# A change to a kernel

A Trainium2 kernel in raw Bass. Each change is traced through the code before it is run; then its result is given, and at the end why.

## The inputs

From the reference program:

~~~python
kernel_name = 'mk_prb_d1_jaxref_r4_78d7f6'
_drawn_inputs = setup_inputs
def setup_inputs(seed: int=0):
    np.random.seed(seed)
    _w = jnp.asarray
    def _L0_attn_setup():
        import jax, jax.numpy as jnp
        import numpy as np
        D_MODEL = 256
        D_STATE = 16
        D_CONV = 4
        EXPAND = 2
        D_INNER = D_MODEL * EXPAND
        B_SZ = 2
        SEQ = 1024
        key = jax.random.key(seed)
        ks = jax.random.split(key, 11)
        rn = lambda i, shape, scale=1.0: jax.random.normal(ks[i], shape, jnp.float32) * scale
        return {'x': rn(0, (B_SZ, SEQ, D_MODEL)), 'W_in': rn(1, (D_MODEL, D_INNER), D_MODEL ** (-0.5)), 'b_in': rn(2, (D_INNER,), 0.01), 'conv_w': rn(3, (D_INNER, 1, D_CONV), 0.1), 'conv_b': rn(4, (D_INNER,), 0.01), 'A': rn(5, (D_STATE, D_STATE), 0.1), 'Bp': rn(6, (D_STATE,)), 'Cp': rn(7, (D_STATE,)), 'Dp': rn(8, (1,)), 'W_out': rn(9, (D_INNER, D_MODEL), D_INNER ** (-0.5)), 'b_out': rn(10, (D_MODEL,), 0.01)}
    _L0_attn_in = _L0_attn_setup()
    def _L0_ffn_setup():
        import jax, jax.numpy as jnp
        import numpy as np
        NUM_HEADS = 16
        TOP_K = 2
        key = jax.random.key(seed)
        ks = jax.random.split(key, 5)
        B, S, D, E = (4, 512, 256, 8)
        scale = 0.02
        return {'x': jax.random.normal(ks[0], (B, S, D), dtype=jnp.float32), 'W_qkv': jax.random.normal(ks[1], (D, 3 * D), dtype=jnp.float32) * scale, 'b_qkv': jnp.zeros((3 * D,), dtype=jnp.float32), 'W_gate': jax.random.normal(ks[2], (D, E), dtype=jnp.float32) * scale, 'b_gate': jnp.zeros((E,), dtype=jnp.float32), 'W_experts': jax.random.normal(ks[3], (E, D, D), dtype=jnp.float32) * scale, 'b_experts': jnp.zeros((E, D), dtype=jnp.float32)}
    _L0_ffn_in = _L0_ffn_setup()
    _d = {'L0_attn_x': _L0_attn_in['x'], 'L0_attn_W_in': _L0_attn_in['W_in'], 'L0_attn_b_in': _L0_attn_in['b_in'], 'L0_attn_conv_w': _L0_attn_in['conv_w'], 'L0_attn_conv_b': _L0_attn_in['conv_b'], 'L0_attn_A': _L0_attn_in['A'], 'L0_attn_Bp': _L0_attn_in['Bp'], 'L0_attn_Cp': _L0_attn_in['Cp'], 'L0_attn_Dp': _L0_attn_in['Dp'], 'L0_attn_W_out': _L0_attn_in['W_out'], 'L0_attn_b_out': _L0_attn_in['b_out'], 'L0_ffn_W_qkv': _L0_ffn_in['W_qkv'], 'L0_ffn_b_qkv': _L0_ffn_in['b_qkv'], 'L0_ffn_W_gate': _L0_ffn_in['W_gate'], 'L0_ffn_b_gate': _L0_ffn_in['b_gate'], 'L0_ffn_W_experts': _L0_ffn_in['W_experts'], 'L0_ffn_b_experts': _L0_ffn_in['b_experts']}
    _x0 = _d['L0_attn_x']
    _d['L0_attn_x'] = jax.random.normal(jax.random.fold_in(jax.random.key(seed), 1), (8, 512, 256), dtype=_x0.dtype)
    del _x0
    return _d
def setup_inputs(seed=0):
    import zlib
    import numpy as np
    out = dict(_drawn_inputs(seed))
    spreads = {'L0_ffn_b_qkv': (0.0, 0.1),
     'L0_ffn_b_gate': (0.0, 0.273),
     'L0_ffn_b_experts': (0.0, 0.361)}
    factors = {'L0_attn_b_in': 8.0, 'L0_attn_b_out': 6.082, 'L0_ffn_W_qkv': 4.433}
    for name, (base, spread) in spreads.items():
        noise = np.random.default_rng([zlib.crc32(name.encode()), seed]).standard_normal(out[name].shape)
        drawn = base * np.exp(spread * noise) if base else spread * noise
        out[name] = jnp.asarray(drawn.astype(out[name].dtype))
    for name, factor in factors.items():
        out[name] = (out[name] * factor).astype(out[name].dtype)
    return out
~~~

## The kernel

This version passes the check below. Parts that the changes do not touch are left out, as marked.

~~~python
from collections import namedtuple
from contextlib import ExitStack
import concourse.bass as bass
from concourse import mybir
F32 = mybir.dt.float32
F32R = mybir.dt.float32r
ALU = mybir.AluOpType
ACT = mybir.ActivationFunctionType
AX = mybir.AxisListType
NB = 8
NG = 4 * NB
STEPS = 8 * NG
# ... lines 13 to 21 stand in the diff
COST = {"T": 0.45, "V": 0.75, "Q": 1.42, "Z": 2.1, "Y": 1.42, "C": 0.45, "M": 1.42, "O": 1.5, "G": 0.9, "B": 0.5,
        "X": 0.1, "P": 0.45}
LAST_READ = {"Y": 2, "X": 1}
ORDER = "T0 T1 Q0 Q1 V0 o2 V1 V2 V3 o3 Z0 Z1 Q2 Q3 Y0 Y1 Y2 Y3 M0 M1 C0 M2 O0 M3 O1 M4 M5 M6 M7 M8 M9 M10 M11 M12 M13 M14 M15"
START = {("T", 0): -16, ("T", 1): -16, ("Q", 0): -15, ("Q", 1): -14, ("V", 0): -13, ("V", 1): -12, ("V", 2): -11,
         ("V", 3): -10}
def plan():
# ... lines 29 to 31 left out
    for b in range(NB):
# ... lines 33 to 39 left out
        if b == 0:
            todo = todo[:12] + [("G", 0, 0)] + [("B", 0, d) for d in range(4)] + todo[12:]
# ... lines 42 to 44 left out
    def soonest(kind, b, i):
        if kind == "T":
# ... lines 47 to 50 left out
        if kind == "V":
            return after(("T", b, 1), 2)
        if kind == "Q":
            s = after(("T", b, 1), 2)
# ... lines 55 to 57 left out
        if kind == "B":
# ... lines 59 to 61 left out
        if kind == "Y":
            s = after(("Z", b, 1), 2) if i == 0 else after(("Y", b, i - 1), 3 if i % 2 == 0 else 2)
            if b == 0:
                s = max(s, after(("B", 0, 3), 2))
# ... lines 66 to 101 left out
    for t in range(FIRST, END):
        if t >= 8 and t % 8 == 0 and t <= STEPS:
            put("X", (t - 8) // 32, t // 8 - 1, t)
        g, late = divmod(t - LAG - 11, 8)
        if late == 0 and 0 <= g < NG:
            put("P", g // 4, g, t)
        if t < 0:
            for (kind, i), s in START.items():
                if s == t:
# ... lines 111 to 117 stand in the diff
            if k is None or min(free) > t:
                break
            kind, b, i = todo.pop(k)
            put(kind, b, i, t)
            spent -= COST[kind]
    assert not todo, todo
    assert all(step["Q", b, i] <= 32 * b + (16 if i > 1 else 0) - 3 for b in range(NB) for i in range(4))
    assert step["B", 0, 3] < LAG
# ... lines 126 to 133 left out
def gate_at(t, engine):
    for b in range(NB):
        first = UNIT["V", b, 3].step + 2
        for n, (name, on) in enumerate(GATE):
# ... lines 138 to 143 left out
def y_at(t, k):
    return [(u.b, u.i) for u in (AT[t - k] if t - k >= FIRST and t - k <= END else ()) if u.kind == "Y"]
def ln_first(b):
    return 32 * b - 26
def program(nc, x, wqk, bqk, wvg, bv, bg, win, bin_, cw, cwt, cb, A, AT_, Bp, Cp, Dp, wout, bout, wexp, bexp, out, kd, rd):
    ctx = ExitStack()
    with ctx:
        def sb(name, shape, dt=F32):
            return ctx.enter_context(nc.sbuf_tensor(name, shape, dt))
        def sem(name):
# ... lines 154 to 164 stand in the diff
        wqkl = sb("wqkl", [128, 2, 512], F32R)
        wvh = sb("wvh", [128, 2, 264], F32R)
        wvl = sb("wvl", [128, 2, 264], F32R)
        winh = sb("winh", [128, 2, 512], F32R)
        winl = sb("winl", [128, 2, 512], F32R)
# ... lines 170 to 186 left out
        th = sb("th", [128, 512])
        ot = sb("ot", [128, 512])
        ident = sb("ident", [128, 128])
        bgb = sb("bgb", [128, 8])
        be = sb("be", [28, 256], F32R)
# ... lines 192 to 202 stand in the diff
        mv = sb("mv", [128, 4, 2])
        rs = sb("rs", [128, 4])
        ve = sb("ve", [128, 4])
        mhalf = sb("mhalf", [128, 4])
        rc = sb("rc", [128, 16])
        at = sb("at", [128, 256])
        mt = sb("mt", [128, NM, 256])
        bq = sb("bq", [128, 4])
        cwc = sb("cwc", [128, 4, 4])
        G = sb("G", [128, 6, 4, 8])
# ... lines 213 to 221 stand in the diff
        V0 = th[0:16, :]
        kp = ys[0:1, :, :].rearrange("p a c -> p (a c)")[:, 0:768]
        Rraw = ys[:, :, :].rearrange("p a c -> p (a c)")[:, 0:640]
        onesf = ot[:, 0:1]
        xhn = xh[:, :].rearrange("p (a c) -> p a c", a=4)
# ... lines 227 to 233 left out
        s_st = [sem(f"stack_in{i}") for i in range(3)]
        s_mr = [sem(f"max_rows_in{i}") for i in range(3)]
        s_kd, s_rd, s_rr = sem("kd_out"), sem("rd_out"), sem("rraw_in")
        s_bt, s_srs = sem("bias_rows_in"), sem("step_rows_in")
        s_br, s_be = sem("bias_raw_in"), sem("be_in")
        s_out = sem("stored")
        s_S, s_ST, s_PV = sem("S_done"), sem("ST_done"), sem("PV_done")
        s_full = [sem(f"bank_full{i}") for i in range(3)]
        s_kx, s_kr = sem("krylov_mm"), sem("response_mm")
        s_free = [sem(f"bank_free{i}") for i in range(3)]
        s_hi = [sem(f"w_hi{i}") for i in range(8)]
        s_ex, s_mh, s_ot = sem("exp_done"), sem("max_hi"), sem("ot_copied")
# ... lines 246 to 248 left out
        s_lo = [sem(f"w_lo{i}") for i in range(8)]
        s_init = sem("vector_init")
        s_mx = sem("max_done")
        s_bn, s_ag, s_ve, s_xn = sem("bn_done"), sem("aggr_done"), sem("var_done"), sem("xn_done")
        s_cv, s_y, s_rc = sem("conv_taps"), sem("y_done"), sem("recip_done")
        s_kv, s_kp, s_Rl = sem("krylov_copied"), sem("kernel_row"), sem("R_lo")
        s_bw, s_bl = sem("bias_products"), sem("b_lo")
        s_id, s_pc, s_pad, s_rs = sem("identity"), sem("pool_consts"), sem("pads"), sem("rstd_done")
        s_hp, s_wr = sem("half_power"), sem("ranks")
        s_xl, s_yl, s_mt, s_ad = sem("x_lo"), sem("y_lo"), sem("mt_added"), sem("att_added")
        s_gate = {"DVE": sem("gate_vector"), "POOL": sem("gate_pool"), "ACT": sem("gate_scalar")}
        def kp_rows(w):
            return w.rearrange("(k p) n -> p k n", p=128)
# ... lines 262 to 273 stand in the diff
        ]
        small = [
            (am[:, 0, :], A), (am[:, 1, :], AT_), (V0[:, 0:1], Bp.rearrange("(p o) -> p o", o=1)),
            (cpc[:, :], Cp.rearrange("(p o) -> p o", o=1)), (dpc[:, :], Dp.rearrange("(p o) -> p o", o=1)),
            (bq[:, :], bqk), (bgb[:, :], bg), (cwc[:, :, :], cw),
        ]
        C_A, C_AT, C_BP, C_CP, C_DP, C_BQ, C_BG, C_CW = range(8)
        def full(kind, b, i):
            u = UNIT[kind, b, i]
            return s_full[u.bank], u.use
        def freed(kind, b, i):
            u = UNIT[kind, b, i]
            return s_free[u.bank], u.frees
        def bank_read(u):
            return (s_mc, u.item + 2) if u.kind in "MO" else (s_free[u.bank], u.frees)
# ... lines 289 to 297 stand in the diff
        @block.tensor
        def _(e):
            def three(P, pairs, start=True, stop=True):
                n, k, ins = 3 * len(pairs), 0, None
                for (lh, ll), (rh, rl) in pairs:
                    for u, v in ((lh, rh), (ll, rh), (lh, rl)):
                        ins = e.matmul(P, u, v, start=(start and k == 0), stop=(stop and k == n - 1))
                        k += 1
                return ins
            def unit(u):
                P, b, i = FB[u.bank], u.b, u.i
# ... lines 309 to 318 stand in the diff
                        ins = e.transpose(P[:, 128 * a:128 * a + 128], ot[:, 128 * a:128 * a + 128], ident[:, :])
                elif u.kind == "T":
                    if b == 0:
                        e.wait_ge(s_id, 2)
                    for a in range(4):
                        if i == 0:
                            e.wait_ge(s_xn, 4 * b + a + 1)
                        ins = e.transpose(P[:, 128 * a:128 * a + 128], xn[:, a, 128 * i:128 * i + 128], ident[:, :])
                elif u.kind == "V":
                    if i == 0:
                        e.wait_ge(*freed("T", b, 1))
                        if b == 0:
                            e.wait_ge(s_lo[W_VG], 1)
                    ts = slice(128 * i, 128 * i + 128)
                    ins = three(P[:, 0:264], [((xTh[:, f, ts], xTl[:, f, ts]), (wvh[:, f, :], wvl[:, f, :]))
                                              for f in range(2)])
                elif u.kind == "Q":
                    half, w = divmod(i, 2)
                    if i == 0:
                        e.wait_ge(*freed("T", b, 1))
                        if b == 0:
                            e.wait_ge(s_lo[W_QK], 1)
                    cs = slice(128 * (2 * w + half), 128 * (2 * w + half) + 128)
                    ins = three(P[:, :], [((wqkh[:, f, cs], wqkl[:, f, cs]), (xTh[:, f, :], xTl[:, f, :]))
                                          for f in range(2)])
                elif u.kind == "Z":
# ... lines 345 to 348 left out
                    fs = slice(128 * i, 128 * i + 128)
                    k = 0
                    for c, (lo, n, r) in enumerate(((0, 512, 128), (128, 384, 128), (256, 256, 128), (256, 256, 0))):
# ... lines 352 to 354 left out
                elif u.kind == "Y":
                    if i == 0:
                        e.wait_ge(*freed("Z", b, 1))
                        if b == 0:
                            e.wait_ge(s_lo[W_IN], 1)
                    ds = slice(128 * i, 128 * i + 128)
                    ins = three(P[:, :], [((winh[:, f, ds], winl[:, f, ds]), (zh[:, f, :], zl[:, f, :]))
                                          for f in range(2)])
                elif u.kind == "C":
                    e.wait_ge(*gate_done(b, "l"))
                    for a in range(4):
                        ins = e.transpose(P[0:28, 128 * a:128 * a + 128], F(cst[:, a, :]), ident[:, :])
                elif u.kind == "M":
                    a, e2 = i % 4, i // 4
                    if b == 0 and a == 0:
                        e.wait_ge(s_lo[W_E[e2]], 1)
                    ts, es = slice(128 * a, 128 * a + 128), slice(512 * e2, 512 * e2 + 512)
                    ins = three(P[:, :], [((xTh[:, f, ts], xTl[:, f, ts]), (weh[:, f, es], wel[:, f, es]))
                                          for f in range(2)])
                elif u.kind == "O":
                    half, a2 = divmod(i, 2)
                    if a2 == 0:
                        e.wait_ge(s_yl, 4 * b + 2 * half + 2)
                        if half == 0:
                            e.wait_ge(*freed("C", b, 0))
                            if b == 0:
                                e.wait_ge(s_be, 48)
                                e.wait_ge(s_lo[W_OUT], 4)
                    for a in (2 * a2, 2 * a2 + 1):
                        o = P[:, 256 * (a % 2):256 * (a % 2) + 256]
                        ts = slice(128 * a, 128 * a + 128)
# ... lines 386 to 390 left out
                elif u.kind == "G":
                    e.wait_ge(s_rr, 16)
                    e.wait_ge(s_pc, 2)
                    for c, (lo, n, r) in enumerate(((0, 512, 128), (128, 384, 128), (256, 256, 128), (384, 128, 128))):
                        ins = e.matmul(P[0:1, lo:lo + n], onesf, Rraw[:, r:r + n], start=(c == 0), stop=(c == 3))
                elif u.kind == "B":
                    if i == 0:
                        e.wait_ge(s_srs, 80)
                        e.wait_ge(s_bw, 1)
# ... lines 400 to 406 stand in the diff
                    e.wait_ge(s_pm0, 2)
                    e.wait_ge(s_c[C_BP], 16)
                else:
                    e.wait_ge(s_kv, 2 * s)
                ins = e.matmul(P[0:16, 0:m], pt, V0[:, 0:m], start=True, stop=True)
# ... lines 412 to 415 left out
            for t in range(FIRST, 0):
                for u in AT[t]:
                    unit(u)
                if -15 <= t < -6:
                    krylov(t + 15)
# ... lines 421 to 466 stand in the diff
        @block.scalar
        def _(e):
            def split(w):
                stg, src, hi, lo, sc = stages[w]
                e.wait_ge(s_w[w], 16)
                e.activation(hi, stg, ACT.Copy, scale=sc).then_inc(s_hi[w], 1)
            def mt_copy(item, P, scale=None):
                if item >= NM:
                    e.wait_ge(s_mt, item - NM + 1)
                if scale is None:
                    return e.copy(mt[:, item % NM, :], P)
                return e.activation(mt[:, item % NM, :], P, ACT.Copy, scale=scale)
            def unit(u):
                P, b, i = FB[u.bank], u.b, u.i
# ... lines 481 to 483 left out
                if u.kind == "T":
                    e.copy(xTh[:, i, :], P[:, :]).then_inc(s_xTh, 1)
                elif u.kind == "V":
                    if b >= 2 and i == 0:
                        e.wait_ge(s_PV, 16 * (b - 1))
                    e.copy(V[:, b % 2, i, :, 0:16], P[:, 0:256].rearrange("p (h d) -> p h d", h=16)).then_inc(s_V, 1)
                elif u.kind == "Q":
                    half, w = divmod(i, 2)
# ... lines 492 to 498 left out
                    e.activation(qkh[:, w, :], P[:, :], ACT.Identity, bias=bq[:, m:m + 1]).then_inc(s_qkh, 1)
                elif u.kind == "Z":
                    e.wait_ge(*full("Z", b, 0))
                    for f in range(2):
                        e.copy(zh[:, f, :], FB[UNIT["Z", b, f].bank][:, :]).then_inc(s_zh, 1)
                elif u.kind == "C":
                    if b:
                        e.wait_ge(*full("O", b - 1, 1))
# ... lines 507 to 517 left out
                elif u.kind == "B":
                    if i == 0:
                        e.wait_ge(s_lo[W_E0], 1)
                        e.wait_ge(s_lo[W_E1], 1)
                    e.copy(Bt[:, i, :], P[:, :]).then_inc(s_free[u.bank], 1)
            def tanh(b, d):
# ... lines 524 to 527 left out
                else:
                    e.wait_ge(*full("B", 0, 3))
                e.activation(th[:, :], ys[:, d % 2, :], ACT.Tanh, scale=0.5).then_inc(s_th, 1)
            def y_hi(b, d):
                e.wait_ge(s_y, 4 * b + d + 1)
                if d >= 2:
                    e.wait_ge(*full("O", b, 1))
                elif b:
                    e.wait_ge(*full("O", b - 1, 3))
                e.copy(yh[:, d % 2, :], th[:, :]).then_inc(s_yh, 1)
            def x_hi(b, a):
                e.wait_ge(s_xn, 4 * b + a + 1)
                if b and a == 0:
                    e.wait_ge(*full("Y", b - 1, 3))
                e.copy(xhn[:, a, :], xn[:, a, :]).then_inc(s_xh, 1)
            def max_hi(g):
                e.wait_ge(*full("X", g // 4, g))
                if g:
                    e.wait_ge(*max_rows(g - 1))
                e.copy(mh[:, :], FB[UNIT["X", g // 4, g].bank][0:16, 0:128]).then_inc(s_mh, 1)
            def before_steps(t):
# ... lines 549 to 561 left out
                elif t == -7:
                    split(W_IN)
                elif t == -5:
                    e.wait_ge(s_br, 48)
                    e.copy(bhi, braw).then_inc(s_bh, 1)
# ... lines 567 to 572 left out
                elif t == 4:
                    e.wait_ge(s_rr, 16)
                    e.copy(Rh[:, :], Rraw).then_inc(s_Rh, 1)
            e.dma_start(stages[W_QK][0], kp_rows(wqk)).then_inc(s_w[W_QK], 16)
            e.dma_start(stages[W_VG][0], kp_rows(wvg)).then_inc(s_w[W_VG], 16)
# ... lines 578 to 593 stand in the diff
                g, late = divmod(t - LAG - 9, 8)
                if late == 0 and 0 <= g < NG:
                    e.wait_ge(s_PV, 4 * g + 4)
                    if g:
                        e.wait_ge(*full("P", (g - 1) // 4, g - 1))
                    else:
                        e.wait_ge(*full("G", 0, 0))
                        e.wait_ge(s_kr, 1)
                    e.copy(ot[:, :], OB[:, :]).then_inc(s_ot, 1)
                for b, d in y_at(t, 3):
                    tanh(b, d)
                for b, d in y_at(t, 4):
# ... lines 606 to 609 left out
                for b, name in gate_at(t, "ACT"):
                    e.wait_ge(*gate_done(b, "s"))
                    e.activation(G[:, 1, :, :], G[:, 0, :, :], ACT.Exp).then_inc(s_gate["ACT"], 1)
                before_steps(t)
        @block.vector
        def _(e):
            def split(w):
                stg, src, hi, lo, sc = stages[w]
                e.wait_ge(s_hi[w], 1)
                if w == W_OUT:
                    for a in range(4):
                        e.scalar_tensor_tensor(out=lo[:, a, :], in0=stg[:, a, :], scalar=sc, in1=F(hi)[:, a, :],
                                               op0=ALU.mult, op1=ALU.subtract).then_inc(s_lo[w], 1)
                else:
                    e.tensor_tensor(lo, stg, F(hi), ALU.subtract).then_inc(s_lo[w], 1)
            def conv(b, d, taps):
                u = UNIT["Y", b, d]
                P, y, n = FB[u.bank], ys[:, d % 2, :], 4 * b + d
                for s in taps:
                    if s == 0:
                        e.wait_ge(s_full[u.bank], u.use)
                        if n >= 2:
                            e.wait_ge(s_y, n - 1)
                        else:
                            e.wait_ge(*full("G", 0, 0))
                            e.wait_ge(s_Rl, 1)
                            e.wait_ge(*freed("B", 0, d))
                            if n == 0:
                                e.wait_ge(s_c[C_CW], 16)
                        if b == 0 and d >= 2:
                            e.wait_ge(*freed("B", 0, d))
                        ins = e.scalar_tensor_tensor(out=y, in0=P[:, :], scalar=cwc[:, d, 3:4], in1=Bt[:, d, :],
                                                     op0=ALU.mult, op1=ALU.add)
                    else:
                        e.wait_ge(s_cv, 3 * n + s)
                        ins = e.scalar_tensor_tensor(out=y[:, s:512], in0=P[:, 0:512 - s], scalar=cwc[:, d, 3 - s:4 - s],
                                                     in1=y[:, s:512], op0=ALU.mult, op1=ALU.add)
                    ins.then_inc(s_free[u.bank] if s == 3 else s_cv, 1)
            def unit(u):
                P, b, i = FB[u.bank], u.b, u.i
                if u.kind == "T":
                    e.wait_ge(s_xTh, 2 * b + i + 1)
                    ins = e.tensor_tensor(xTl[:, i, :], P[:, :], F(xTh[:, i, :]), ALU.subtract)
# ... lines 653 to 660 left out
                elif u.kind == "Q":
                    half, w = divmod(i, 2)
                    m = 2 * w + half
                    e.wait_ge(s_qkh, 4 * b + i + 1)
                    ins = e.scalar_tensor_tensor(out=qkl[:, w, :], in0=P[:, :], scalar=bq[:, m:m + 1],
                                                 in1=F(qkh[:, w, :]), op0=ALU.add, op1=ALU.subtract)
                elif u.kind == "Z" and i == 1:
                    for f in range(2):
                        v = UNIT["Z", b, f]
                        e.wait_ge(s_zh, 2 * b + f + 1)
                        e.tensor_tensor(zl[:, f, :], FB[v.bank][:, :], F(zh[:, f, :]),
                                        ALU.subtract).then_inc(s_free[v.bank], 1)
                    return
                elif u.kind == "Y":
# ... lines 675 to 681 stand in the diff
                ins.then_inc(s_free[u.bank], 1)
            def max_lo(g):
                u = UNIT["X", g // 4, g]
                e.wait_ge(s_mh, g + 1)
                e.tensor_tensor(ml[:, :], FB[u.bank][0:16, 0:128], F(mh[:, :]),
                                ALU.subtract).then_inc(s_free[u.bank], 1)
            def normalise(g):
                u = UNIT["P", g // 4, g]
                O4 = FB[u.bank][:, :].rearrange("p (a c) -> p a c", c=32)
# ... lines 691 to 700 left out
            def gate(b, name):
# ... lines 702 to 706 left out
                src = 2 if name in ("x0", "q0") else 0
                if name == "m":
                    for a in range(4):
                        e.wait_ge(*freed("V", b, a))
                    ins = e.tensor_reduce(g4[:, 0, :], G[:, 0, :, :], AX.X, ALU.max)
                elif name == "z":
                    after("e")
                    ins = e.tensor_reduce(g4[:, 1, :], G[:, 1, :, :], AX.X, ALU.add)
# ... lines 715 to 717 left out
                elif name[0] == "x":
                    after(*(("g",) if name == "x0" else ("d", "q0")))
                    ins = e.tensor_reduce(g4[:, 3, :], G[:, src, :, :], AX.X, ALU.max)
                elif name[0] == "q":
                    after("x" + name[1])
                    ins = e.tensor_tensor(G[:, 3, :, :], G[:, src, :, :], bc(g4[:, 3, :]), ALU.is_ge)
                elif name[0] == "y":
                    after("w" + name[1])
                    ins = e.tensor_reduce(g4[:, 4, :], G[:, 3, :, :], AX.X, ALU.max)
                elif name[0] == "k":
                    after("y" + name[1])
                    ins = e.tensor_tensor(G[:, 4 + int(name[1]), :, :], G[:, 3, :, :], bc(g4[:, 4, :]), ALU.is_equal)
                elif name == "d":
                    after("k0")
                    ins = e.scalar_tensor_tensor(out=G[:, 0, :, :], in0=G[:, 4, :, :], scalar=-2.0, in1=G[:, 2, :, :],
                                                 op0=ALU.mult, op1=ALU.add)
# ... lines 734 to 740 stand in the diff
                if 0 <= k < 4:
                    if b:
                        e.wait_ge(*x_loaded(b))
                        e.wait_ge(s_xn, 4 * (b - 1) + k + 1)
                    else:
# ... lines 746 to 752 left out
                if 5 <= k < 9:
                    a = k - 5
                    if a == 0:
                        e.wait_ge(s_rs, b + 1)
                        if b:
                            e.wait_ge(s_xl, 4 * b)
                            e.wait_ge(*full("T", b - 1, 1))
                        if b == 1:
                            e.wait_ge(s_lo[W_E3], 1)
# ... lines 762 to 768 stand in the diff
                    e.tensor_copy(Pm[:, (s + 1) % 2, :], P[0:16, 256:288]).then_inc(s_kv, 1)
                e.tensor_copy(V0[:, m:2 * m], P[0:16, 0:m]).then_inc(s_kv, 1)
            def before_steps(t):
                if t == -16:
                    split(W_QK)
                    e.wait_ge(s_lo[W_QK], 1)
                    e.memset(srow[:, 0:3], 0.0).then_inc(s_init, 1)
                elif t == -14:
                    split(W_VG)
                elif t == -11:
                    e.wait_ge(s_bt, 48)
                    e.tensor_tensor(bwr[0:4, :], bwr[0:4, :], binr, ALU.mult).then_inc(s_bw, 1)
                elif t == -10:
                    split(W_E0)
                elif t == -7:
                    split(W_IN)
# ... lines 785 to 791 stand in the diff
                elif t == -5:
                    e.wait_ge(s_bh, 1)
                    e.tensor_tensor(blo, braw, F(bhi), ALU.subtract).then_inc(s_bl, 1)
                elif t == -3:
                    split(W_E2)
                elif t == -2:
                    split(W_OUT)
                elif t == 1:
                    split(W_E3)
# ... lines 801 to 825 stand in the diff
                                           op1=ALU.mult).then_inc(s_y, 1)
                g, late = divmod(t - LAG - 12, 8)
                if late == 0 and 0 <= g < NG:
                    normalise(g)
                for b, name in gate_at(t, "DVE"):
# ... lines 831 to 837 left out
        def _(e):
# ... lines 839 to 859 left out
            def gate(b, name):
# ... lines 861 to 878 left out
                elif name == "c":
                    e.wait_ge(*gate_done(b, "t"))
                    if b:
                        e.wait_ge(s_mc, UNIT["M", b - 1, 15].item + 2)
                        e.wait_ge(*full("C", b - 1, 0))
# ... lines 884 to 890 stand in the diff
            def before_steps(t):
                if t == -9:
                    e.wait_ge(s_hi[W_E1], 1)
                    stg, src, hi, lo, sc = stages[W_E1]
                    e.tensor_tensor(lo, stg, F(hi), ALU.subtract).then_inc(s_lo[W_E1], 1)
# ... lines 896 to 907 stand in the diff
            e.affine_select(out=ident[:, :], in_=ident[:, :], compare_op=ALU.not_equal, fill=1.0, base=0,
                            pattern=[[-1, 128]], channel_multiplier=1).then_inc(s_id, 1)
            e.wait_ge(s_ve, 1)
# ... lines 911 to 920 stand in the diff
            e.memset(onesf, 1.0).then_inc(s_pc, 1)
            e.wait_ge(s_pc, 2)
            e.memset(kp, 0.0).then_inc(s_pc, 1)
            e.wait_ge(s_pc, 3)
            for t in range(FIRST, END + 4):
# ... lines 926 to 928 left out
                g, late = divmod(t - LAG - 13, 8)
# ... lines 930 to 939 left out
                for b in range(NB):
                    a = t - XH_STEP[b]
                    if 0 <= a < 4:
                        e.wait_ge(s_xh, 4 * b + a + 1)
                        e.tensor_tensor(xln[:, a, :], xn[:, a, :], F(xhn[:, a, :]), ALU.subtract).then_inc(s_xl, 1)
                for b, d in y_at(t, 4):
                    e.wait_ge(s_yh, 4 * b + d + 1)
                    e.tensor_tensor(yl[:, d % 2, :], th[:, :], F(yh[:, d % 2, :]), ALU.subtract).then_inc(s_yl, 1)
                before_steps(t)
        @block.sync
        def _(e):
# ... lines 951 to 953 left out
                e.dma_start(stages[w][0], kp_rows(stages[w][1])).then_inc(s_w[w], 16)
            def load_x(b):
                e.dma_start(acc[:, b % 3, :, :], x[b].rearrange("(a p) d -> p a d", p=128)).then_inc(s_x[b % 3], 16)
            def stack(g):
                r, p = g % 3, 64 * (g % 2)
                b, half = g // 4, g % 4 // 2
# ... lines 960 to 973 stand in the diff
                e.dma_start(out[b].rearrange("(a p) d -> p a d", p=128), acc[:, b % 3, :, :]).then_inc(s_out, 16)
            for a in range(4):
                e.dma_start(acc[:, 0, a, :], x[0, 128 * a:128 * a + 128, :]).then_inc(s_x0[a], 16)
            for c in (C_BQ, C_BG, C_A, C_AT, C_BP, C_CP, C_DP):
                load_const(c)
            for w in (W_E0, W_E1, W_IN, W_E2, W_OUT):
                load_w(w)
            load_const(C_CW)
            e.wait_ge(s_lo[W_VG], 1)
            e.dma_start(bwr[0:4, :], cwt).then_inc(s_bt, 16)
# ... lines 984 to 990 stand in the diff
            e.dma_start(kd[:, 0:768], kp).then_inc(s_kd, 16)
            e.wait_ge(s_kd, 16)
            e.dma_start(bass.AP(rd.tensor, 0, [[897, 128], [1, 767]]),
                        bass.AP(kd.tensor, 1, [[0, 128], [1, 767]])).then_inc(s_rd, 16)
            e.wait_ge(s_rd, 16)
            e.dma_start(Rraw, rd[:, 127:767]).then_inc(s_rr, 16)
            e.wait_ge(s_bl, 1)
            for rows, src in ((slice(0, 10), bhi), (slice(10, 20), blo), (slice(20, 28), bhi[0:8, :])):
                e.dma_start(F(be[rows, :]), F(src)).then_inc(s_be, 16)
            e.wait_ge(s_lo[W_E2], 1)
            load_x(1)
            e.wait_ge(*freed("T", 0, 1))
            e.wait_ge(s_xl, 4)
            load_w(W_E3)
            e.wait_ge(s_lo[W_OUT], 4)
            load_x(2)
            for t in range(0, END + 4):
                if t == 6:
                    e.wait_ge(*freed("G", 0, 0))
                    e.wait_ge(s_kr, 1)
                    for k, shift in enumerate((0, 1, 2, 3, 3)):
                        e.dma_start(srs[k:k + 1, :], srow[:, shift:shift + 512]).then_inc(s_srs, 16)
                g, late = divmod(t - 9, 8)
                if late == 0 and 0 <= g < NG:
                    max_row(g)
                g, late = divmod(t + 4, 8)
                if late == 0 and 2 <= g < NG:
                    stack(g)
                b, late = divmod(t - LAG - 38, 32)
# ... lines 1020 to 1024 left out
            e.wait_ge(s_out, 16 * NB)
def kernel(**inputs):
    import numpy as _np
    import concourse.bacc as _bacc
    from concourse import mybir as _mybir
    from concourse.bass_utils import run_bass_kernel_spmd as _run
# ... lines 1031 to 1037 stand in the diff
        "wqk": heads(wqkv[:, 0:512]),
        "bqk": heads(bqkv[0:512]).reshape(4, 128).T,
        "wvg": _np.concatenate([wqkv[:, 512:768], t["L0_ffn_W_gate"]], axis=1),
        "bv": bqkv[512:768].reshape(1, 256),
        "bg": _np.broadcast_to(t["L0_ffn_b_gate"], (128, 8)),
        "win": t["L0_attn_W_in"],
        "bin": _np.broadcast_to(t["L0_attn_b_in"], (4, 512)),
        "cw": t["L0_attn_conv_w"].reshape(4, 128, 4).transpose(1, 0, 2),
        "cwt": t["L0_attn_conv_w"].T,
        "cb": t["L0_attn_conv_b"].reshape(1, 512),
        "A": t["L0_attn_A"],
        "AT": t["L0_attn_A"].T,
# ... lines 1050 to 1053 left out
        "bout": t["L0_attn_b_out"].reshape(1, 256),
        "wexp": t["L0_ffn_W_experts"].transpose(1, 0, 2).reshape(256, 2048),
# ... lines 1056 to 1069 left out
~~~

## The check

Each version is built for the chip and then run in the instruction-level simulator with its race detector on. The run must end, and the outputs must be finite and agree with the reference within bounds. A version can fail by a data race, a semaphore race, a deadlock, NaN or inf, wrong values, a read of memory that it has not written, or a refusal by the build. The simulator fills memory that was never written with NaN and refuses most reads of bytes that still belong to an earlier tile.

## Change 1, to the kernel above

~~~diff
--- before.py
+++ after.py
@@ -13,9 +13,9 @@
 LAG = 11
 FIRST = -16
 END = STEPS + LAG + 8
-NP = 6
+NP = 3
 NM = 2
-STEP_US = 3.5
+STEP_US = 3.0
 W_QK, W_VG, W_E0, W_E1, W_IN, W_OUT, W_E2, W_E3 = range(8)
 W_E = (W_E0, W_E1, W_E2, W_E3)
 Unit = namedtuple("Unit", "kind b i step bank use frees item before")
@@ -111,7 +111,7 @@
                     put(kind, 0, i, t)
                     todo.remove((kind, 0, i))
             continue
-        budget = STEP_US - (0.48 if t < STEPS else 0) - (0.98 if LAG <= t < STEPS + LAG else 0)
+        budget = STEP_US - (0.33 if t < STEPS else 0) - (0.9 if LAG <= t < STEPS + LAG else 0)
         spent = min(spent, 0) + budget
         while spent > 0:
             k = next((k for k, u in enumerate(todo) if soonest(*u) <= t), None)
@@ -154,11 +154,13 @@
             return ctx.enter_context(nc.semaphore(name))
         def F(ap):
             return ap.bitcast(F32)
-        PS = [ctx.enter_context(nc.psum_tensor(f"PS{i}", [128, 512], F32)) for i in range(8)]
-        SB, TB, OB, FB = PS[0:2], PS[2:4], PS[4], PS[5:8]
-        qst = sb("qst", [98, 3, 4, 512], F32R)
-        kst = sb("kst", [98, 3, 4, 512], F32R)
-        Pt = sb("Pt", [128, NP, 512])
+        PS = [ctx.enter_context(nc.psum_tensor(f"PS{i}", [128, 512], F32)) for i in range(4)]
+        OB, FB = PS[0], PS[1:4]
+        SB = ctx.enter_context(nc.psum_tensor("SB", [128, 2, 512], F32))
+        TB = ctx.enter_context(nc.psum_tensor("TB", [128, 2, 512], F32))
+        qst = sb("qst", [128, 3, 2, 512], F32R)
+        kst = sb("kst", [128, 3, 2, 512], F32R)
+        Pt = sb("Pt", [128, NP, 2, 512])
         qkh = sb("qkh", [128, 2, 512], F32R)
         qkl = sb("qkl", [128, 2, 512], F32R)
         wqkh = sb("wqkh", [128, 2, 512], F32R)
@@ -192,11 +194,11 @@
         cpad = sb("cpad", [128, 4, 8])
         cT = sb("cT", [28, 512], F32R)
         cst = sb("cst", [128, 4, 28], F32R)
-        braw = Pt[32:42, 2, 0:256]
-        bhi = Pt[32:42, 3, 0:256].bitcast(F32R)
-        blo = Pt[32:42, 3, 256:512].bitcast(F32R)
+        braw = Pt[32:42, 1, 0, 0:256]
+        bhi = Pt[32:42, 1, 1, 0:256].bitcast(F32R)
+        blo = Pt[32:42, 1, 1, 256:512].bitcast(F32R)
         wr = sb("wr", [128, 8])
-        mx = sb("mx", [128, 2, 16])
+        mx = sb("mx", [128, 2, 2, 8])
         mh = sb("mh", [16, 128], F32R)
         ml = sb("ml", [16, 128], F32R)
         st6 = sb("st6", [128, 4, 6])
@@ -213,9 +215,9 @@
         g4 = sb("g4", [128, 6, 4])
         cpc = sb("cpc", [16, 1])
         dpc = sb("dpc", [1, 1])
-        srow = Pt[0:1, 0:2, :].rearrange("p a c -> p (a c)")
-        bwr = Pt[0:5, 2, :]
-        binr = Pt[0:4, 3, :]
+        srow = Pt[0:1, 0, :, :].rearrange("p a c -> p (a c)")
+        bwr = Pt[0:5, 1, 0, :]
+        binr = Pt[0:4, 1, 1, :]
         srs = th[0:5, :]
         am = ot[0:16, 128:160].rearrange("p (a c) -> p a c", a=2)
         Pm = ot[0:16, 192:256].rearrange("p (a c) -> p a c", a=2)
@@ -262,12 +264,12 @@
         def flat2(ap):
             return ap.rearrange("p a c -> p (a c)").rearrange("p (k n) -> p k n", k=2)
         stages = [
-            (Pt[:, 0:2, :], wqk, wqkh[:, :, :], wqkl[:, :, :], 1.0),
-            (Pt[:, 2:4, :].rearrange("p a c -> p (a c)")[:, 0:528].rearrange("p (k n) -> p k n", k=2), wvg,
+            (Pt[:, 0, :, :], wqk, wqkh[:, :, :], wqkl[:, :, :], 1.0),
+            (Pt[:, 1, :, :].rearrange("p a c -> p (a c)")[:, 0:528].rearrange("p (k n) -> p k n", k=2), wvg,
              wvh[:, :, :], wvl[:, :, :], 1.0),
             (Bt[:, 0:2, :], wexp[:, 0:512], weh[:, :, 0:512], wel[:, :, 0:512], 1.0),
             (Bt[:, 2:4, :], wexp[:, 512:1024], weh[:, :, 512:1024], wel[:, :, 512:1024], 1.0),
-            (Pt[:, 4:6, :], win, winh[:, :, :], winl[:, :, :], 1.0),
+            (Pt[:, 2, :, :], win, winh[:, :, :], winl[:, :, :], 1.0),
             (acc[:, 2, :, :], wout, wouth[:, :, :], woutl[:, :, :], 0.5),
             (flat2(acc[:, 1, :, :]), wexp[:, 1024:1536], weh[:, :, 1024:1536], wel[:, :, 1024:1536], 1.0),
             (flat2(xn[:, :, :]), wexp[:, 1536:2048], weh[:, :, 1536:2048], wel[:, :, 1536:2048], 1.0),
@@ -289,9 +291,9 @@
         def gate_done(b, name):
             return s_gate[dict(GATE)[name]], gate_count(b, name)
         def stacked(g):
-            return s_st[g % 3], 128 * (g // 3 + 1)
+            return s_st[g % 3], 192 * (g // 3 + 1)
         def max_rows(g):
-            return s_mr[g % 3], 32 * (g // 3 + 1)
+            return s_mr[g % 3], 64 * (g // 3 + 1)
         def x_loaded(b):
             return s_x[b % 3], 16 * (b // 3 if b % 3 == 0 else b // 3 + 1)
         block = ctx.enter_context(nc.Block())
@@ -309,10 +311,10 @@
                 if u.before is not None:
                     e.wait_ge(*bank_read(u.before))
                 if u.kind == "X":
-                    e.wait_ge(s_mx, 16 * i + 16)
+                    e.wait_ge(s_mx, 8 * i + 8)
                     if i == 0:
                         e.wait_ge(s_id, 2)
-                    ins = e.transpose(P[0:16, 0:128], mx[:, i % 2, :], ident[:, :])
+                    ins = e.transpose(P[0:16, 0:128], mx[:, i % 2, :, :].rearrange("p h c -> p (h c)"), ident[:, :])
                 elif u.kind == "P":
                     e.wait_ge(s_ot, i + 1)
                     for a in range(4):
@@ -400,7 +402,7 @@
                     ins = e.matmul(P[:, :], bwr[:, 128 * i:128 * i + 128], srs, start=True, stop=True)
                 ins.then_inc(s_full[u.bank], 1)
             def krylov(s):
-                P = TB[s % 2]
+                P = TB[:, s % 2, :]
                 m = 1 << s
                 pw, pt = Pm[:, s % 2, 0:16], Pm[:, s % 2, 16:32]
                 if s == 0:
@@ -421,46 +423,48 @@
                 elif t == -6:
                     e.wait_ge(s_kv, 17)
                     e.wait_ge(s_c[C_CP], 16)
-                    e.matmul(TB[1][0:1, :], cpc[:, :], V0[:, :], start=True, stop=True).then_inc(s_kr, 1)
+                    e.matmul(TB[0:1, 1, :], cpc[:, :], V0[:, :], start=True, stop=True).then_inc(s_kr, 1)
             for t in range(END):
-                for n in (2 * t, 2 * t + 1) if t < STEPS else ():
-                    g, j, a = n // 16, n % 16 // 4, n % 4
-                    if n >= 2:
-                        e.wait_ge(s_mx, n - 1)
-                    if n % 16 == 0:
+                if t < STEPS:
+                    g, a, jj = t // 8, t % 8 // 2, t % 2
+                    if t:
+                        e.wait_ge(s_mx, t)
+                    if t % 8 == 0:
                         e.wait_ge(*stacked(g))
-                        if g < 3:
-                            e.wait_ge(s_pad, (2, 5, 8)[g])
-                            if g == 0:
-                                e.wait_ge(s_init, 1)
-                    e.matmul(SB[n % 2][:, :], qst[0:96, g % 3, j, 128 * a:128 * a + 128], kst[0:96, g % 3, j, :],
-                             start=True, stop=True).then_inc(s_S, 1)
-                if 0 <= t - LAG < STEPS:
-                    for n in (2 * (t - LAG), 2 * (t - LAG) + 1):
-                        g, a, j = n // 16, n % 16 // 4, n % 4
-                        if n >= 2:
-                            e.wait_ge(s_ex, n - 1)
-                        else:
-                            e.wait_ge(s_kp, 1)
-                        if n % 16 == 0:
-                            e.wait_ge(*max_rows(g))
-                        e.matmul(TB[n % 2][:, :], kst[0:98, g % 3, j, 128 * a:128 * a + 128], qst[0:98, g % 3, j, :],
-                                 start=True, stop=True).then_inc(s_ST, 1)
-                m, odd = divmod(t - LAG - 2, 2)
+                    for h in range(2):
+                        rows = slice(64 * h, 64 * h + 48)
+                        ins = e.matmul(SB[:, h, :], qst[rows, g % 3, jj, 128 * a:128 * a + 128],
+                                       kst[rows, g % 3, jj, :], start=True, stop=True)
+                    ins.then_inc(s_S, 1)
+                T = t - LAG
+                if 0 <= T < STEPS:
+                    g, a, jj = T // 8, T % 8 // 2, T % 2
+                    if T:
+                        e.wait_ge(s_ex, T)
+                    else:
+                        e.wait_ge(s_kp, 1)
+                    if T % 8 == 0:
+                        e.wait_ge(*max_rows(g))
+                    for h in range(2):
+                        rows = slice(64 * h, 64 * h + 50)
+                        ins = e.matmul(TB[:, h, :], kst[rows, g % 3, jj, 128 * a:128 * a + 128],
+                                       qst[rows, g % 3, jj, :], start=True, stop=True)
+                    ins.then_inc(s_ST, 1)
+                m, odd = divmod(T - 2, 2)
                 if odd == 0 and 0 <= m < 4 * NG:
                     g, a = m // 4, m % 4
-                    e.wait_ge(s_ex, 4 * m + 4)
+                    e.wait_ge(s_ex, 2 * m + 2)
                     if a == 0:
                         if g:
                             e.wait_ge(s_ot, g)
                         else:
-                            e.wait_ge(s_init, 2)
+                            e.wait_ge(s_init, 1)
                             e.wait_ge(s_pc, 1)
                         if g % 4 == 0:
                             e.wait_ge(s_V, 4 * (g // 4) + 4)
                     for j in range(4):
                         ins = e.matmul(OB[32 * j:32 * j + 17, :], V[:, g // 4 % 2, a, 4 * (g % 4) + j, :],
-                                       Pt[:, (4 * m + j) % NP, :], start=(a == 0), stop=(a == 3))
+                                       Pt[:, (2 * m + j % 2) % NP, j // 2, :], start=(a == 0), stop=(a == 3))
                     ins.then_inc(s_PV, 1)
                 for u in AT[t]:
                     unit(u)
@@ -578,16 +582,16 @@
             for t in range(FIRST, END + 1):
                 for u in AT[t - 1] if t > FIRST else ():
                     unit(u)
-                if 0 <= t - LAG < STEPS:
-                    for n in (2 * (t - LAG), 2 * (t - LAG) + 1):
-                        e.wait_ge(s_ST, n + 1)
-                        if n >= NP:
-                            e.wait_ge(s_PV, (n - NP) // 4 + 1)
-                        elif n == 0:
-                            e.wait_ge(*full("B", 0, 3))
-                            e.wait_ge(s_be, 48)
-                            e.wait_ge(s_lo[W_IN], 1)
-                        e.activation(Pt[:, n % NP, :], TB[n % 2][:, :], ACT.Exp, scale=0.25).then_inc(s_ex, 1)
+                T = t - LAG
+                if 0 <= T < STEPS:
+                    e.wait_ge(s_ST, T + 1)
+                    if T >= NP:
+                        e.wait_ge(s_PV, (T - NP) // 2 + 1)
+                    elif T == 0:
+                        e.wait_ge(*full("B", 0, 3))
+                        e.wait_ge(s_be, 48)
+                        e.wait_ge(s_lo[W_IN], 1)
+                    e.activation(Pt[:, T % NP, :, :], TB[:, :, :], ACT.Exp, scale=0.25).then_inc(s_ex, 1)
                 g, late = divmod(t - 8, 8)
                 if late == 0 and 0 <= g < NG:
                     max_hi(g)
@@ -675,7 +679,7 @@
                     return conv(b, i, (0, 1))
                 elif u.kind == "G":
                     e.wait_ge(s_full[u.bank], u.use)
-                    e.wait_ge(s_init, 4)
+                    e.wait_ge(s_init, 3)
                     ins = e.tensor_copy(srow[:, 3:515], P[0:1, :])
                 else:
                     return
@@ -734,7 +738,7 @@
                 else:
                     after("h0", "h1")
                     if b == 0:
-                        e.wait_ge(s_init, 3)
+                        e.wait_ge(s_init, 2)
                     ins = e.tensor_tensor(cst[:, :, 20:28], cpad[:, :, :], F(cst[:, :, 0:8]), ALU.subtract)
                 ins.then_inc(s_gate["DVE"], 1)
             def layer_norm(b, k):
@@ -762,7 +766,7 @@
                     e.tensor_scalar(xn[:, a, :], acc[:, b % 3, a, :], mv[:, a, 0:1], rs[:, a:a + 1], ALU.subtract,
                                     ALU.mult).then_inc(s_xn, 1)
             def krylov(s):
-                P = TB[s % 2]
+                P = TB[:, s % 2, :]
                 m = 1 << s
                 e.wait_ge(s_kx, s + 1)
                 if s < 8:
@@ -785,7 +789,7 @@
                 elif t == -6:
                     e.wait_ge(s_kr, 1)
                     e.wait_ge(s_pc, 3)
-                    e.tensor_copy(kp[:, 256:768], TB[1][0:1, :]).then_inc(s_kp, 1)
+                    e.tensor_copy(kp[:, 256:768], TB[0:1, 1, :]).then_inc(s_kp, 1)
                     e.wait_ge(s_kp, 1)
                     e.wait_ge(s_c[C_DP], 16)
                     e.tensor_tensor(kp[:, 256:257], kp[:, 256:257], dpc[:, :], ALU.add).then_inc(s_kp, 1)
@@ -801,25 +805,24 @@
                 elif t == 4:
                     e.wait_ge(s_Rh, 1)
                     e.tensor_tensor(Rl[:, :], Rraw, F(Rh[:, :]), ALU.subtract).then_inc(s_Rl, 1)
-            e.memset(F(qst[64:96, 0, :, :]), 0.0).then_inc(s_init, 1)
             e.memset(OB[:, :], 0.0).then_inc(s_init, 1)
             e.memset(F(cst[:, :, :]), 1.0).then_inc(s_init, 1)
             for k in range(9):
                 layer_norm(0, k)
             for t in range(FIRST, END + 1):
-                for n in (2 * t, 2 * t + 1) if 0 <= t < STEPS else ():
-                    g = n // 16
-                    e.wait_ge(s_S, n + 1)
-                    if n % 16 == 0 and g >= 2:
+                if 0 <= t < STEPS:
+                    g, a, jj = t // 8, t % 8 // 2, t % 2
+                    e.wait_ge(s_S, t + 1)
+                    if t % 8 == 0 and g >= 2:
                         e.wait_ge(*full("X", (g - 2) // 4, g - 2))
-                    e.tensor_reduce(mx[:, g % 2, n % 16:n % 16 + 1], SB[n % 2][:, :], AX.X, ALU.max).then_inc(s_mx, 1)
+                    e.tensor_reduce(mx[:, g % 2, :, 4 * jj + a], SB[:, :, :], AX.X, ALU.max).then_inc(s_mx, 1)
                 for u in AT[t - 1] if t > FIRST else ():
                     unit(u)
+                for b, d in y_at(t, 2):
+                    conv(b, d, (2, 3))
                 g, late = divmod(t - 8, 8)
                 if late == 0 and 0 <= g < NG:
                     max_lo(g)
-                for b, d in y_at(t, 2):
-                    conv(b, d, (2, 3))
                 for b, d in y_at(t, 3):
                     e.wait_ge(s_th, 4 * b + d + 1)
                     e.scalar_tensor_tensor(out=th[:, :], in0=th[:, :], scalar=1.0, in1=ys[:, d % 2, :], op0=ALU.add,
@@ -884,7 +887,7 @@
                     ins = e.tensor_tensor(cpad[:, :, :], G[:, 2, :, :], G[:, 1, :, :], ALU.mult)
                 else:
                     if b == 0:
-                        e.wait_ge(s_init, 3)
+                        e.wait_ge(s_init, 2)
                     e.wait_ge(*gate_done(b, "c"))
                     ins = e.tensor_copy(c2[:, :, int(name[1]), 0:8], cpad[:, :, :])
                 ins.then_inc(s_gate["POOL"], 1)
@@ -896,12 +899,9 @@
                 elif t == -8:
                     e.wait_ge(s_xl, 2)
                     for r in (1, 2):
-                        e.memset(F(qst[64:96, r, :, :]), 0.0).then_inc(s_pad, 1)
-                        e.wait_ge(s_pad, 3 * r)
-                        e.memset(F(kst[64:96, r, :, :]), 0.0).then_inc(s_pad, 1)
-                        e.wait_ge(s_pad, 3 * r + 1)
-                        e.memset(F(kst[96:98, r, :, :]), -1.0).then_inc(s_pad, 1)
-                        e.wait_ge(s_pad, 3 * r + 2)
+                        for h in range(2):
+                            e.memset(F(kst[64 * h + 32:64 * h + 64, r, :, :]), -1.0).then_inc(s_pad, 1)
+                            e.wait_ge(s_pad, 2 * r + h + 1)
             e.memset(mhalf[:, :], -0.5).then_inc(s_hp, 1)
             e.memset(ident[:, :], 0.0).then_inc(s_id, 1)
             e.wait_ge(s_id, 1)
@@ -911,10 +911,9 @@
             e.wait_ge(s_hp, 1)
             e.tensor_tensor(rs[:, :], ve[:, :], mhalf[:, :], ALU.pow).then_inc(s_rs, 1)
             e.wait_ge(s_rs, 1)
-            e.memset(F(kst[64:96, 0, :, :]), 0.0).then_inc(s_pad, 1)
-            e.wait_ge(s_pad, 1)
-            e.memset(F(kst[96:98, 0, :, :]), -1.0).then_inc(s_pad, 1)
-            e.wait_ge(s_pad, 2)
+            for h in range(2):
+                e.memset(F(kst[64 * h + 32:64 * h + 64, 0, :, :]), -1.0).then_inc(s_pad, 1)
+                e.wait_ge(s_pad, h + 1)
             for k in range(8):
                 e.memset(wr[:, k:k + 1], float(8 - k)).then_inc(s_wr, 1)
             e.memset(V[:, :, :, :, 16:17], 1.0).then_inc(s_pc, 1)
@@ -960,14 +959,21 @@
                 for i in (0, 1):
                     e.wait_ge(*freed("Q", b, 2 * half + i))
                 if g >= 3:
-                    e.wait_ge(s_ST, 16 * (g - 2))
-                for dst, row, src, w in ((qst, 0, qkh, 0), (qst, 1, qkh, 0), (qst, 2, qkl, 0), (qst, 3, qkl, 0),
-                                         (kst, 0, qkh, 1), (kst, 1, qkl, 1), (kst, 2, qkh, 1), (kst, 3, qkl, 1)):
-                    e.dma_start(F(dst[16 * row:16 * row + 16, r, :, :]), F(src[p:p + 64, w, :])).then_inc(s_st[r], 16)
+                    e.wait_ge(s_ST, 8 * (g - 2))
+                else:
+                    e.wait_ge(s_pad, 2 * g + 2)
+                for h in range(2):
+                    src = slice(p + 32 * h, p + 32 * h + 32)
+                    for k, (q_part, k_part) in enumerate(((qkh, qkh), (qkh, qkl), (qkl, qkh))):
+                        dst = slice(64 * h + 16 * k, 64 * h + 16 * k + 16)
+                        e.dma_start(F(qst[dst, r, :, :]), F(q_part[src, 0, :])).then_inc(s_st[r], 16)
+                        e.dma_start(F(kst[dst, r, :, :]), F(k_part[src, 1, :])).then_inc(s_st[r], 16)
             def max_row(g):
                 e.wait_ge(*freed("X", g // 4, g))
-                for k, m in enumerate((mh, ml)):
-                    e.dma_start(F(qst[96 + k:97 + k, g % 3, :, :]), F(m[:, :])).then_inc(s_mr[g % 3], 16)
+                for h in range(2):
+                    for k, m in enumerate((mh, ml)):
+                        row = slice(64 * h + 48 + k, 64 * h + 49 + k)
+                        e.dma_start(F(qst[row, g % 3, :, :]), F(m[8 * h:8 * h + 8, :])).then_inc(s_mr[g % 3], 16)
             def store(b):
                 e.wait_ge(s_ad, 4 * b + 4)
                 e.wait_ge(s_mt, max(UNIT["O", b, 3].item, UNIT["M", b, 15].item) + 2)
@@ -984,7 +990,7 @@
             e.dma_start(bwr[4:5, :], cb).then_inc(s_bt, 16)
             e.dma_start(binr, bin_).then_inc(s_bt, 16)
             for rows, src in ((slice(32, 40), bexp), (slice(40, 41), bout), (slice(41, 42), bv)):
-                e.dma_start(Pt[rows, 2, 0:256], src).then_inc(s_br, 16)
+                e.dma_start(Pt[rows, 1, 0, 0:256], src).then_inc(s_br, 16)
             stack(0)
             stack(1)
             e.wait_ge(s_kp, 2)
@@ -1031,7 +1037,7 @@
     t = {k: _np.ascontiguousarray(v) for k, v in inputs.items()}
     def heads(w):
         s = w.shape[:-1]
-        return w.reshape(*s, -1, 4, 16).swapaxes(-1, -2).reshape(*s, -1)
+        return w.reshape(*s, -1, 2, 2, 16).swapaxes(-1, -2).reshape(*s, -1)
     wqkv, bqkv = t["L0_ffn_W_qkv"], t["L0_ffn_b_qkv"]
     lay = {
         "x": t["L0_attn_x"],
~~~

### Trace

1. The diff, hunk by hunk.
 - `NP` 6 to 3, `STEP_US` and the budget: the plan shifts.
 - PSUM: `SB`, `TB` become two-bank tensors; `OB, FB = PS[0], PS[1:4]`.
 - `qst`/`kst` become [128, 3, 2, 512]; `Pt` becomes [128, 3, 2, 512].
 - `braw`, `bhi`, `blo`, `srow`, `bwr`, `binr` and the stages are re-addressed in `Pt`; `mx` becomes [128, 2, 2, 8].
 - `stacked` is 192 per use, `max_rows` 64.
 - Tensor: X and krylov are re-addressed, the S and ST loops count one per step, and PV waits `s_ex` 2m+2.
 - Scalar: one exp per step. Vector: one reduce per step, a `qst` memset dropped, `s_init` renumbered, `conv` moved before `max_lo`.
 - Pool: pads of -1.0 on rows 32:64 of each half. Sync: `stack`, `max_row`, bias load. Host: `heads`.

2. Space. PSUM holds 4 single banks plus 2 + 2, which is 8. Old `qst` was 3·4·512·4 = 24576 bytes per partition; the new one is 12288. `Pt` stays 12288. SBUF shrinks.

3. `Pt` aliases. Old slots 0:2 are new [0], 2:4 are [1], 4:6 are [2]. Flat, `srow` covers slot 0, and `bwr` is old slot 2 = [1,0]. `binr` is old slot 3 = [1,1], and `braw` [1,0], `bhi`/`blo` [1,1] follow. `wvg` flat 0:528 within [1] has the same bytes. The mapping is byte-identical, so the old ordering among these carries over.

4. Does the first exp still protect all aliases? T=0 writes `Pt[:,0]`, both former slots 0 and 1. `srow` is read by the `srs` DMAs; B waits `s_srs` 80, and exp 0 waits full B3. T=1 writes [1], which needs `bwr` (B3) and `bhi` (`s_be` 48) finished: waited at T=0. T=2 writes [2], read by the `W_IN` split: `s_lo[W_IN]` covers it, and the lo split itself followed hi. `braw` is read for `blo`, and `s_be` 48 follows `s_bl`. Covered, since Scalar waited these before.

5. Head layout. `heads` maps columns (…, 2, 2, 16) with the last two swapped: for each group of 4 heads the order is h, then d, then jj, so column 32h + 2d + jj, head 2h + jj. `stack` takes source rows `p+32h` to +32, into 16 partitions × [2, 512]. Row-major pairing gives partition d, slot jj = source row 2d + jj. That matches. q and k within 0:512 are each 256 columns in groups of 64, so `p = 64*(g%2)` still fits.

6. Product rows. Rows 0:16 give qh·kh, 16:32 qh·kl, 32:48 ql·kh. The ql·kl term is dropped, which is small, and `three` already works that way. S uses rows 64h to +48, K=48 starting at 0 or 64. ST uses 50 rows: `qst` rows 48, 49 hold mh, ml and `kst` rows 48, 49 hold -1.0. That yields S^T minus the max.

7. Pads. Memset on `kst[64h+32:64h+64]` starts at 32 and 96, 32 partitions. Rows 32:48 are then overwritten by the stack's third k DMA. Is that ordered? Sync waits `s_pad` 2g+2: g=0 needs 2, and the early Pool memsets give 1, 2. r=1 gives `2*1+h+1` = 3, 4, and g=1 needs 4. r=2 gives 5, 6, and g=2 needs 6. For g≥3 rows 48:50 of `kst` keep -1.0, never rewritten. The tensor side no longer waits `s_pad`, but it waits `stacked(g)`, whose DMAs were issued after that wait, so the order is transitive.

8. Could sync's new `s_pad` wait deadlock? `stack(0)` needs 2: Pool reaches that before its loop, after its own `rs` and after `s_ve`, which Vector produces in `layer_norm(0, k)` before its loop. That LN waits on `s_x0` loads, which sync issued earlier. `stack(1)` needs 4: the Pool t=-8 memsets, after `s_xl` 2. In the earlier code Pool had the same `s_xl` 2 wait. What does sync hold back meanwhile? After `stack(1)` come `s_kp` 2, kd, rd, `Rraw`, be, and x1. Pool before t=-8 has t=-9, `s_hi[W_E1]`, and the `s_xl` increments from its own loop at `XH_STEP[0]`. Does Pool's `s_hi[W_E1]` need a later sync DMA? `load_w(W_E1)` was issued before `bwr`. Scalar's `W_IN` split at -7 and `bhi` at t=-5 come later; the `W_E1` split is not in the printed lines, but its DMA is early. Pool's `s_xl` needs `s_xh`, from Scalar's `x_hi`, needing `s_xn` alone for b=0. None needs `stack(1)`.

9. `stack(0)` also waits freed Q(0, 0..1), at steps -15 and -14. Those need T and the `W_QK` splits, all before. `s_xl` 2 comes from xln, which lives in a left-out alias; xn is ready early. Vector at t=-6 waits `s_kr` and `s_pc` 3; Pool sets `s_pc` before its loop. No cycle appears.

10. `stack` counts: 2 halves × 3 × 2 = 12 DMAs × 16 = 192. Matches. `max_row`: 4 × 16 = 64. Matches. Slots are by g%3: slot r's next stack for g waits `s_ST` 8(g-2), which is group g-3's last ST. The S reads of g-3 come earlier on the same PE queue, and matmuls complete in order. Source `qkh`/`qkl` reuse: left-out Q lines wait `stacked(...)`, through the function.

11. `max_row(g)` writes `qst` rows 48, 49 and 112, 113. While S of g reads rows 0:48 there is no overlap. Previous readers ST g-3 are done, because sync waited `s_ST` in `stack(g)`. Row source: `m[8h:8h+8, :]`, 8×128 into [1, 2, 512]: flat order is row 4jj+a, position 128a. `mx[:, g%2, h, 4jj+a]` transposed gives row 8h + 4jj + a. Matches. NaN check: S never reads rows 48:50; ST waits `max_rows`.

12. The t loops. t=0: g=0, a=0, jj=0; t=1: jj=1; t=255: g=31, a=3, jj=1. S at t waits `s_mx` ≥ t, so the reduce of t-1 has freed both SB banks. Vector waits `s_S` t+1. Only the second matmul increments; PE matmuls complete in order. The X wait is 8i+8. Reduce output `mx[:, g%2, :, 4jj+a]` is [128, 2]; input [128, 2, 512] reduced over X gives [128, 2]. Reading two banks with one instruction is stated as allowed on TRN2. VectorE reads only one tensor. The shape fits.

13. Do the two matmuls of a pair conflict? They sit at rows 0:48 and 64:112, different row groups, and the Trainium skill's PSUM page says different row tiles may not write one bank at the same time. Here h=0 and h=1 use different banks of `SB`. But consecutive users of a bank: FB, OB and TB are different banks. SB h=1 of t and SB h=1 of t+1 share a row tile and are separated by `s_mx`. K=48 or 50 needs a 64-row tile at 0 or 64: legal.

 Full-array matmuls to FB follow row-tiled ones in other banks. `mt`-like `FB` groups are unchanged. X transposes use K=128.

14. ST at T waits `s_ex` ≥ T, so exp T-1 has drained TB. T=0 waits `s_kp` 1, the copy from `TB[0:1,1,:]`. Krylov's last use of bank 0 is s=8: Vector's `s_kv` 17 is awaited at t=-6 on PE. Previously T=0 used bank 0 and n=1 bank 1 with the same `s_kp` 1. Sound. In the old code `TB[1]` had the same role.

15. Exp: waits `s_ST` T+1, writes `Pt[T%3]`. Reuse: T≥3 waits `s_PV` (T-3)//2+1. Slot T-3 is read by PV m=(T-3)//2. Correct. PV m at T=2m+2 waits `s_ex` 2m+2 and reads slots (2m + j%2)%3, half j//2. Head j = 2h+jj with h=j//2, jj=j%2, a = m%4, since T%8//2 = a. V head index 4(g%4)+j matches. Deadlock? On PE at step T=2m+2, ST T comes first and waits `s_ex` T = 2m+2. Exp 2m+1 needs PV count (2m-2)//2+1 = m, that is PV m-1, issued at T=2m. Good. Exp 2m+2 needs (2m-1)//2+1 = m; fine. Exp 2m+3 needs m+1, PV m issued at T=2m+2, before ST 2m+3. Good. The tail: the last m=127 at T=256, t=267, END = 256+11+8 = 275. Fine.

16. `ot` copy at Scalar `s_PV` 4g+4 at t-LAG-9 = 8g: PV m=4g+3 issued at T=8g+8, copied at T=8g+9; PV 4g+4 at T=8g+10 waits `s_ot`. At T=8g+9 Scalar runs exp first: it needs PV (8g+6)//2+1 = 4g+4. At T=8g+10 it follows. No deadlock.

17. `s_init` renumbering. Order: OB 1, `cst` 2, `srow` at t=-16 3. PE needs OB: 1. Gate needs `cst`: 2. G needs 3. Other `s_init` waits in left-out code, if any, are not visible. A stale threshold of 3 would still be met. Semaphore races: all increments come from Vector in order. The `s_pad` increments: Pool alone, each waited before the next.

18. Vector's order: `conv(2,3)` now precedes `max_lo`. Does that hang? `conv` (2,3) waits `s_cv` from its own engine. Scalar's `max_hi` of g waits on X and on `max_rows(g-1)`. Scalar's tanh follows conv at t and waits on it, after `max_hi` in its own order. `max_hi` does not wait on `max_lo` of the same g. Conv frees a Y bank that PE may need; freeing earlier cannot hurt. Fine.

19. PSUM bank order in the plan is recomputed by `plan()` with asserts on Q, B and leftover. Does `STEP_US` 3.0 fit? Per-step budgets: warm 3.0 - 0.33 - 0.9 = 1.77; over 32 steps 56.6. Old 3.5-0.48-0.98 = 2.04, 65.3. Costs per batch: T 0.9, V 3, Q 5.68, Z 4.2, Y 5.68, C 0.45, M 22.7, O 3.0, X/P not charged there: total about 45.6 (O as 2 units; 48.6 if four). It fits in 56.6. Pre-LAG the budget is 2.67, so B by step 11 depends on about 11·2.67 = 29 units of cost; before G and B in todo come 12 entries: with the START items removed the first twelve are not printed exactly. Old budget there 3.02, 33. B3 must be below 11; `todo[:12]` without the START items is roughly Z0 Z1 Q2 Q3, costing with G and B about 4.2+2.8+G 0.9+B 2 ≈ 10. It fits. LN offsets hang on fixed steps, `gate_at` on the step of V3; the Q assert guards only the Q steps.

20. Does the Y delay hit fixed stores? `store` at t-LAG-38 = 32b waits semaphores, and a plan that shifts M, O late only matters if sync stalls on things PE needs. With load below budget, M finishes inside its 32-step window. The `load_x` position is unseen.

21. Stack reads of Q: `stack(g)` at t+4 = 8g, so t=8g-4. For g even in half 0 of b, t=32b-4; Q0, Q1 at most 32b-3 by the assert, against sync at 32b-4. Sync waiting is harmless there. S(g) needs it at 8g.

22. `be_in`: `e.dma_start(Pt[rows, 1, 0, 0:256])` writes `braw` rows 32:42, at the same bytes as before. B's matmul reads `bwr` rows 0:5. Disjoint.

23. Weighing. The riskiest new access is the third k DMA over `kst` rows 32:48 that Pool has just set to -1.0; `e.wait_ge(s_pad, 2 * g + 2)` on sync closes it. Next is the two-bank exp over `Pt[T % 3]`, closed by `(T - NP) // 2 + 1`. The head permutation, max rows and counts agree. Residual risk is in the recomputed schedule, whose full body is left out. The forecast is a pass.

Verdict before the run: it passes the check (chance of passing: 80 in 100).

### Result

The version passed the check. It also gave the right result on a Trainium2 chip.

## Why change 1 passed

A near version deadlocked:

~~~text
DeadlockException: Deadlock detected!
simulate(): machine quiescent with 22 timeline(s) still parked — deadlock:
  core 0 I-10946: parked on SemWait { wait: SyncWait { sync_type: semaphore, id: 145, ant_name: Some("bank_free0"), wait_mode: sem_ge_imm, wait_value: Some(12), wait_reg: None }, receive_overhead_ns: 0 }
  core 0 I-5369: parked on SemWait { wait: SyncWait { sync_type: semaphore, id: 140, ant_name: Some("bank_full0"), wait_mode: sem_ge_imm, wait_value: Some(20), wait_reg: None }, receive_overhead_ns: 4 }
[cut]
~~~

From that version to this one:

~~~diff
--- before.py
+++ after.py
@@ -819,9 +819,9 @@
                 for u in AT[t - 1] if t > FIRST else ():
                     unit(u)
+                for b, d in y_at(t, 2):
+                    conv(b, d, (2, 3))
                 g, late = divmod(t - 8, 8)
                 if late == 0 and 0 <= g < NG:
                     max_lo(g)
-                for b, d in y_at(t, 2):
-                    conv(b, d, (2, 3))
                 for b, d in y_at(t, 3):
                     e.wait_ge(s_th, 4 * b + d + 1)
~~~

The most fragile place is Vector's order within a step in which `X` is issued. `max_lo(g)` waits on `s_mh`. `max_hi` raises that only after `e.wait_ge(*full("X", g // 4, g))`, and the tensor queue issues `X` only after `e.wait_ge(*bank_read(u.before))`. For a `Y` unit the bank is released by tap 3: `ins.then_inc(s_free[u.bank] if s == 3 else s_cv, 1)`. `y_at(t, 2)` runs that tap two steps after `Y`, which can be the very step of `X`.

With `max_lo(g)` first, Vector waits for `X`, while `X` waits for the `conv(b, d, (2, 3))` queued behind it. The passing version puts `conv` first, so the bank is released before Vector waits. The near version's message fits: one timeline is parked on `bank_free0` at 12 and another on `bank_full0` at 20. Moving `conv` is the only difference. That these two waits are sync's for `X` in `max_row` and Scalar's in `max_hi` is likely; the message names neither engine nor unit.

The starting kernel also had `max_lo` first and passed. Likely its plan never gave `X` a bank held by such a `Y`, and the changed `STEP_US` and budget moved the units. The bank assignment is left out. The rule comes from the code and the message: each engine's waits block everything queued behind them.

The trace in hindsight. Step 18 looked at the deciding lines, but only asked whether the new order could hang. Its "freeing earlier cannot hurt" is true, yet it missed that the old order now does hang. The pass was therefore forecast without the main risk being identified; the pad, `s_PV` and head-order checks in steps 5, 7 and 15 hold on recount. Step 19's total of 45.6 takes "O as 2 units"; `ORDER` lists `o2`, `o3`, `O0` and `O1`, so four, giving 48.63, still under 56.6. Step 22 names the wrong semaphore: the loads into `Pt[rows, 1, 0, 0:256]` increment `s_br` (`bias_raw_in`), while `be_in` is `s_be`; its point about disjoint rows stands. Steps 10, 19, 20 and 21 lean on left-out lines of the plan, the Q waits or the sync loop. The result settles the doubts about the recomputed schedule and the store position in the simulator, and the reported chip result was right too.

To carry over. When a change alters the schedule that hands out shared PSUM banks, check each step in which one engine both waits for a new use of a bank and releases an older one: the release must be queued before the wait.
